# Second layer norm pipelined one group further ahead: statistics two groups early, and transposes, logits, router steps and route transposes moved earlier in the slot loop, with a padded residual buffer

A Trainium2 kernel in raw Bass, reviewed for correctness before it was run.

## The reference

~~~python
import numpy as np
import jax
import jax.numpy as jnp
def _softmax(x, axis=-1):
    return jax.nn.softmax(x, axis=axis)
def _gelu(x):
    return jax.nn.gelu(x, approximate=True)
def _silu(x):
    return jax.nn.silu(x)
def _sigmoid(x):
    return jax.nn.sigmoid(x)
def _layernorm(x, axis=-1, eps=1e-05):
    m = jnp.mean(x, axis=axis, keepdims=True)
    v = jnp.var(x, axis=axis, keepdims=True)
    return (x - m) / jnp.sqrt(v + eps)
def _scatter_add(tgt, idx, src, axis=0):
    return tgt.at[idx].add(src)
def _segment_sum(src, seg, n):
    return jax.ops.segment_sum(src, seg, n)
kernel_name = 'mk_xattn_ffn_d1_seqx_r8_ab7498'
def setup_inputs(seed: int=0):
    np.random.seed(seed)
    _w = jnp.asarray
    def _rec_inputs():
        import jax
        import jax.numpy as jnp
        _rk = jax.random.key(seed)
        x = -0.0003929 + 0.9999 * jax.random.normal(jax.random.fold_in(_rk, 1), (16, 128, 128), jnp.float32)
        _lenS = 128 - jax.random.randint(jax.random.fold_in(_rk, 7), (16,), 0, max(1, 128 // 4) + 1, jnp.int32)
        _lenS2 = 77 - jax.random.randint(jax.random.fold_in(_rk, 8), (16,), 0, max(1, 77 // 4) + 1, jnp.int32)
        _ctx_1024P = jax.random.normal(jax.random.fold_in(_rk, 11), (16, 16, 128), jnp.float32)
        _ctx_1024c = jax.random.dirichlet(jax.random.fold_in(_rk, 511), 0.3 * jnp.ones((16,), jnp.float32), (16, 77))
        _ctx_1024t = jnp.einsum('bsk,bkd->bsd', _ctx_1024c, _ctx_1024P)
        _ctx_1024t = _ctx_1024t * jax.lax.rsqrt(jnp.mean(jnp.square(_ctx_1024t)) + 1e-12) * 0.953939
        ctx_1024 = -3.05549e-07 + 0.0199987 * (_ctx_1024t + 0.3 * jax.random.normal(jax.random.fold_in(_rk, 611), (16, 77, 128), jnp.float32))
        return (x, ctx_1024)
    x, ctx_1024 = _rec_inputs()
    def _L0_xattn_setup():
        import jax, jax.numpy as jnp
        import numpy as np
        E, T, H, F = (8, 256, 128, 512)
        key = jax.random.key(seed)
        k1, k2, k3 = jax.random.split(key, 3)
        x = jax.random.normal(k1, (E, T, H), dtype=jnp.float32)
        w1 = jax.random.normal(k2, (E, F, H), dtype=jnp.float32) * 0.02
        w2 = jax.random.normal(k3, (E, F, H), dtype=jnp.float32) * 0.02
        return {'x': x, 'w1': w1, 'w2': w2}
    _L0_xattn_all = _L0_xattn_setup()
    _L0_xattn_in = {k: v for k, v in _L0_xattn_all.items() if k in ()}
    del _L0_xattn_all
    def _L0_ffn_setup():
        import jax, jax.numpy as jnp
        import numpy as np
        H = 128
        M = 64
        E = 16
        TOP_K = 2
        SCALE = 2.5
        NORM_TOPK = True
        B, S = (1, 128)
        def _moe(x, gate_w, w_gate, w_up, w_down, ws_gate, ws_up, ws_down):
            T = x.shape[0]
            shared = jax.nn.silu(x @ ws_gate) * (x @ ws_up) @ ws_down
            scores = jax.nn.sigmoid(x.astype(jnp.float32) @ gate_w.T.astype(jnp.float32))
            topk_w, topk_idx = jax.lax.top_k(scores, TOP_K)
            if NORM_TOPK and TOP_K > 1:
                topk_w = topk_w / (topk_w.sum(-1, keepdims=True) + 1e-20)
            topk_w = topk_w * SCALE
            route = jnp.zeros((T, E), topk_w.dtype).at[jnp.arange(T)[:, None], topk_idx].set(topk_w)
            g = jnp.einsum('th,ehm->etm', x, w_gate)
            u = jnp.einsum('th,ehm->etm', x, w_up)
            eo = jnp.einsum('etm,emh->eth', jax.nn.silu(g) * u, w_down)
            routed = jnp.einsum('te,eth->th', route.astype(x.dtype), eo)
            return routed + shared
        key = jax.random.key(seed)
        ks = jax.random.split(key, 8)
        std = 0.02
        return {'hidden_states': jax.random.normal(ks[0], (B, S, H), jnp.float32), 'gate_w': jax.random.normal(ks[1], (E, H), jnp.float32) * std, 'w_gate': jax.random.normal(ks[2], (E, H, M), jnp.float32) * std, 'w_up': jax.random.normal(ks[3], (E, H, M), jnp.float32) * std, 'w_down': jax.random.normal(ks[4], (E, M, H), jnp.float32) * std, 'ws_gate': jax.random.normal(ks[5], (H, M), jnp.float32) * std, 'ws_up': jax.random.normal(ks[6], (H, M), jnp.float32) * std, 'ws_down': jax.random.normal(ks[7], (M, H), jnp.float32) * std}
    _L0_ffn_all = _L0_ffn_setup()
    _L0_ffn_in = {k: v for k, v in _L0_ffn_all.items() if k in ('gate_w', 'w_gate', 'w_up', 'w_down', 'ws_gate', 'ws_up', 'ws_down')}
    del _L0_ffn_all
    return {'x': x, 'ctx_1024': ctx_1024, 'L0_ffn_gate_w': _L0_ffn_in['gate_w'], 'L0_ffn_w_gate': _L0_ffn_in['w_gate'], 'L0_ffn_w_up': _L0_ffn_in['w_up'], 'L0_ffn_w_down': _L0_ffn_in['w_down'], 'L0_ffn_ws_gate': _L0_ffn_in['ws_gate'], 'L0_ffn_ws_up': _L0_ffn_in['ws_up'], 'L0_ffn_ws_down': _L0_ffn_in['ws_down']}
def reference(x, ctx_1024, L0_ffn_gate_w, L0_ffn_w_gate, L0_ffn_w_up, L0_ffn_w_down, L0_ffn_ws_gate, L0_ffn_ws_up, L0_ffn_ws_down):
    import jax
    import jax.numpy as jnp
    def _L0_xattn_ref(x, w1, w2):
        import jax, jax.numpy as jnp
        import numpy as np
        E, T, H, F = (8, 256, 128, 512)
        h = jnp.einsum('eth,efh->etf', x, w1)
        a = jax.nn.gelu(h, approximate=True)
        return jnp.einsum('etf,efh->eth', a, w2)
    def _L0_ffn_ref(hidden_states, gate_w, w_gate, w_up, w_down, ws_gate, ws_up, ws_down):
        import jax, jax.numpy as jnp
        import numpy as np
        H = 128
        M = 64
        E = 16
        TOP_K = 2
        SCALE = 2.5
        NORM_TOPK = True
        B, S = (1, 128)
        def _moe(x, gate_w, w_gate, w_up, w_down, ws_gate, ws_up, ws_down):
            T = x.shape[0]
            shared = jax.nn.silu(x @ ws_gate) * (x @ ws_up) @ ws_down
            scores = jax.nn.sigmoid(x.astype(jnp.float32) @ gate_w.T.astype(jnp.float32))
            topk_w, topk_idx = jax.lax.top_k(scores, TOP_K)
            if NORM_TOPK and TOP_K > 1:
                topk_w = topk_w / (topk_w.sum(-1, keepdims=True) + 1e-20)
            topk_w = topk_w * SCALE
            route = jnp.zeros((T, E), topk_w.dtype).at[jnp.arange(T)[:, None], topk_idx].set(topk_w)
            g = jnp.einsum('th,ehm->etm', x, w_gate)
            u = jnp.einsum('th,ehm->etm', x, w_up)
            eo = jnp.einsum('etm,emh->eth', jax.nn.silu(g) * u, w_down)
            routed = jnp.einsum('te,eth->th', route.astype(x.dtype), eo)
            return routed + shared
        b, s, h = hidden_states.shape
        x = hidden_states.reshape(-1, h)
        out = _moe(x, gate_w, w_gate, w_up, w_down, ws_gate, ws_up, ws_down)
        return out.reshape(b, s, h)
    x = x + _L0_xattn_ref(_layernorm(x, axis=-1), ctx_1024, ctx_1024)
    x = x + _L0_ffn_ref(_layernorm(x, axis=-1), L0_ffn_gate_w, L0_ffn_w_gate, L0_ffn_w_up, L0_ffn_w_down, L0_ffn_ws_gate, L0_ffn_ws_up, L0_ffn_ws_down)
    return x
_drawn_inputs = setup_inputs
def setup_inputs(seed=0):
    import zlib
    import numpy as np
    out = dict(_drawn_inputs(seed))
    spreads = {}
    factors = {'L0_ffn_gate_w': 8.0,
     'L0_ffn_w_gate': 7.88,
     'L0_ffn_w_up': 7.844,
     'L0_ffn_w_down': 7.826,
     'L0_ffn_ws_gate': 8.0,
     'L0_ffn_ws_up': 8.0,
     'L0_ffn_ws_down': 8.0}
    for name, (base, spread) in spreads.items():
        noise = np.random.default_rng([zlib.crc32(name.encode()), seed]).standard_normal(out[name].shape)
        drawn = base * np.exp(spread * noise) if base else spread * noise
        out[name] = jnp.asarray(drawn.astype(out[name].dtype))
    for name, factor in factors.items():
        out[name] = (out[name] * factor).astype(out[name].dtype)
    return out
~~~

## The kernel before

This version passed the check below.

~~~python
from contextlib import ExitStack
import concourse.bass as bass
from concourse import mybir
def xattn_moe_kernel(nc, x, ctx_kv, ctx_t, gate_t, w_gate, w_up, w_down, ws_gu, ws_down, eye, eye16, spread01, out):
    f32 = mybir.dt.float32
    f32r = mybir.dt.float32r
    bf16 = mybir.dt.bfloat16
    ALU = mybir.AluOpType
    ACT = mybir.ActivationFunctionType
    S, B, H = x.shape
    C = ctx_kv.shape[0]
    E, M = gate_t.shape[1], ws_down.shape[0]
    GB = 4
    NG = B // GB
    T = GB * S
    PAIRS = E // 2
    SLOTS = PAIRS + 1
    WARM = [14, 2, 1, 2, 2, 2]
    LAG = 4
    GBUF = 4
    ABUF = 8
    EPS = 1e-5
    TOPK_EPS = 1e-20
    ROUTE_SCALE = 2.5
    TOP = 2
    TINY = 1e-20
    SATURATED = 20.0
    ABSENT = -3.0
    RPARTS = 3
    BN6, BN2 = 6, 2
    MAX8 = 8
    es = ExitStack()
    with es:
        def sb(name, shape, dt):
            return es.enter_context(nc.sbuf_tensor(name, shape, dt))
        def psum(name):
            return es.enter_context(nc.psum_tensor(name, [128, 512], f32))
        def sem(name):
            return es.enter_context(nc.semaphore(name))
        xs = sb("xs", [S, B, H], f32)
        cs = sb("cs", [C, B, H], f32)
        xn1 = sb("xn1", [S, B, H], f32)
        xn1T = sb("xn1T", [H, 2, GB, S], f32)
        csT = sb("csT", [H, B, C], f32)
        gel = sb("gel", [C, 2, GB, S], f32)
        xn2 = sb("xn2", [S, GB, H], f32)
        xn2T = sb("xn2T", [H, T], f32)
        xH = sb("xH", [H, B * S], f32r)
        xL = sb("xL", [H, B * S], f32r)
        wraw = sb("wraw", [H, 3, E * M], f32)
        wH = sb("wH", [H, 3, E * M], f32r)
        wL = sb("wL", [H, 3, E * M], f32r)
        shraw = sb("shraw", [H, 2 * M], f32)
        shH = sb("shH", [H, 2 * M], f32r)
        shL = sb("shL", [H, 2 * M], f32r)
        shd = sb("shd", [128, H], f32)
        shdH = sb("shdH", [128, H], f32r)
        shdL = sb("shdL", [128, H], f32r)
        gwT = sb("gwT", [H, E], f32)
        silu_s = sb("silu_s", [128, 2, T], f32)
        gated = sb("gated", [128, GBUF, T], f32)
        act = sb("act", [128, ABUF, T], f32)
        actH = sb("actH", [128, ABUF, T], f32r)
        actL = sb("actL", [128, ABUF, T], f32r)
        sh_silu = sb("sh_silu", [128, T], f32)
        sh_act = sb("sh_act", [128, T], f32)
        sh_parts = sb("sh_parts", [128, T], f32r)
        yT = sb("yT", [H, T], f32)
        st1 = sb("st1", [S, B, BN6], f32)
        mv1 = sb("mv1", [S, B, BN2], f32)
        rs1 = sb("rs1", [S, B], f32)
        ve1 = sb("ve1", [S, B], f32)
        nb1 = sb("nb1", [S, B], f32)
        st2 = sb("st2", [S, GB, BN6], f32)
        mv2 = sb("mv2", [S, GB, BN2], f32)
        rs2 = sb("rs2", [S, GB], f32)
        ve2 = sb("ve2", [S, GB], f32)
        nb2 = sb("nb2", [S, GB], f32)
        nm2 = sb("nm2", [S, GB], f32)
        epsc = sb("epsc", [S, GB], f32)
        minus1 = sb("minus1", [S, GB], f32)
        mhalf = sb("mhalf", [S, B], f32)
        SC = E + MAX8 - TOP
        above = sb("above", [S, GB, E], f32)
        near0 = sb("near0", [S, GB, E], f32)
        logit = sb("logit", [S, GB, E], f32)
        logit_c = sb("logit_c", [S, GB, E], f32)
        logit_r = sb("logit_r", [S, GB, E], f32)
        logit_silu = sb("logit_silu", [S, GB, E], f32)
        score = sb("score", [S, GB, SC], f32)
        top8 = sb("top8", [S, GB, MAX8], f32)
        top2 = sb("top2", [S, GB, MAX8], f32)
        picked = sb("picked", [S, GB, SC], f32)
        rsum = sb("rsum", [S, GB], f32)
        rinv = sb("rinv", [S, GB], f32)
        r1 = sb("r1", [S, GB, E], f32)
        r2 = sb("r2", [S, GB, E], f32)
        r3 = sb("r3", [S, GB, E], f32)
        rparts = sb("rparts", [S, GB, 128], bf16)
        routeT = sb("routeT", [RPARTS * E, T], bf16)
        spread = sb("spread", [RPARTS * E, PAIRS, 2, M], bf16)
        warm = sb("warm", [128, T // 2], f32)
        identf = sb("identf", [128, 128], f32)
        identb = sb("identb", [128, 128], bf16)
        pG = [psum("pG0"), psum("pG1")]
        pU = [psum("pU0"), psum("pU1")]
        pR = [psum("pR0"), psum("pR1")]
        pY = psum("pY")
        pA = psum("pA")
        ld_x = [sem(f"ld_x{g}") for g in range(NG)]
        ld_c0 = sem("ld_c0")
        ld_c = sem("ld_c")
        ld_ct0 = sem("ld_ct0")
        ld_ct = sem("ld_ct")
        ld_gw = sem("ld_gw")
        ld_eye = sem("ld_eye")
        ld_eye16 = sem("ld_eye16")
        ld_spread = sem("ld_spread")
        ld_sh = sem("ld_sh")
        ld_shd = sem("ld_shd")
        ld_w = [sem(f"ld_w{i}") for i in range(3)]
        pool_seq = sem("pool_seq")
        dve_seq = sem("dve_seq")
        score_pad = sem("score_pad")
        warm_in = sem("warm_in")
        mv1_ok = sem("mv1_ok")
        rs1_ok = sem("rs1_ok")
        nb1_ok = sem("nb1_ok")
        xn1_ok = sem("xn1_ok")
        xn1a_ok = sem("xn1a_ok")
        xn1_ps = sem("xn1_ps")
        xn1T_ok = sem("xn1T_ok")
        h_ps = sem("h_ps")
        gel_ok = sem("gel_ok")
        att_ps = sem("att_ps")
        x1_ok = sem("x1_ok")
        whi_ok = sem("whi_ok")
        wlo_ok = sem("wlo_ok")
        mv2_ok = sem("mv2_ok")
        rs2_ok = sem("rs2_ok")
        nb2_ok = sem("nb2_ok")
        xn2_ok = sem("xn2_ok")
        xn2_ps = sem("xn2_ps")
        xn2T_ok = sem("xn2T_ok")
        xH_ok = sem("xH_ok")
        xL_ok = sem("xL_ok")
        lg_ps = sem("lg_ps")
        logit_ok = sem("logit_ok")
        lsilu_ok = sem("lsilu_ok")
        score_ok = sem("score_ok")
        rp_ok = sem("rp_ok")
        rt_ps = sem("rt_ps")
        rt_ok = sem("rt_ok")
        gate_ps = sem("gate_ps")
        up_ps = sem("up_ps")
        r_ps = sem("r_ps")
        silu_ok = sem("silu_ok")
        gated_ok = sem("gated_ok")
        act_ok = sem("act_ok")
        shaH_ok = sem("shaH_ok")
        shaL_ok = sem("shaL_ok")
        actH_ok = sem("actH_ok")
        actL_ok = sem("actL_ok")
        y_ps = sem("y_ps")
        yT_ok = sem("yT_ok")
        yt_ps = sem("yt_ps")
        y_ok = sem("y_ok")
        st_out = sem("st_out")
        xn1T_v = [xn1T[:, i] for i in range(2)]
        gel_v = [gel[:, i] for i in range(2)]
        def sh_bank(g):
            return pU[1] if isinstance(g, int) and g == 0 else pU[0]
        def bcast(ap2, n):
            return ap2.unsqueeze(2).to_broadcast([S, GB, n])
        block = es.enter_context(nc.Block())
        @block.sync
        def _(sp):
            def load_x(b0, b1, done):
                sp.dma_start(xs[:, b0:b1, :], x[:, b0:b1, :]).then_inc(done, 16)
            load_x(0, GB, ld_x[0])
            load_x(GB, 2 * GB, ld_x[1])
            sp.dma_start(identf[:, :], eye).then_inc(ld_eye, 16)
            sp.dma_start(csT[:, 0:GB, :], ctx_t[:, 0:GB, :]).then_inc(ld_ct0, 16)
            load_x(2 * GB, 3 * GB, ld_x[2])
            sp.dma_start(cs[:, 0:GB, :], ctx_kv[:, 0:GB, :]).then_inc(ld_c0, 16)
            sp.dma_start(shraw[:, :], ws_gu).then_inc(ld_sh, 16)
            load_x(3 * GB, B, ld_x[3])
            sp.dma_start(wraw[:, 0], w_gate).then_inc(ld_w[0], 16)
            sp.dma_start(csT[:, GB:B, :], ctx_t[:, GB:B, :]).then_inc(ld_ct, 16)
            sp.dma_start(cs[:, GB:B, :], ctx_kv[:, GB:B, :]).then_inc(ld_c, 16)
            sp.dma_start(wraw[:, 1], w_up).then_inc(ld_w[1], 16)
            sp.dma_start(gwT[:, :], gate_t).then_inc(ld_gw, 16)
            sp.dma_start(identb[:, :], eye16).then_inc(ld_eye16, 16)
            sp.dma_start(spread[:, :, :, :], spread01).then_inc(ld_spread, 16)
            sp.dma_start(wraw[:, 2], w_down).then_inc(ld_w[2], 16)
            sp.dma_start(shd[0:M, :], ws_down).then_inc(ld_shd, 16)
            sp.dma_start(shd[M:2 * M, :], ws_down).then_inc(ld_shd, 16)
            def store(g):
                sp.wait_ge(y_ok, g + 1)
                sp.dma_start(out[:, bass.ds(g * GB, GB), :], xs[:, bass.ds(g * GB, GB), :]).then_inc(st_out, 16)
            with sp.Fori(0, NG) as g:
                store(g)
            sp.wait_ge(st_out, 16 * NG)
        @block.gpsimd
        def _(pool):
            seq = [0]
            def chain(ins):
                seq[0] += 1
                ins.then_inc(pool_seq, 1)
                pool.wait_ge(pool_seq, seq[0])
            pool.memset(epsc[:, :], EPS)
            pool.memset(minus1[:, :], -1.0)
            chain(pool.memset(mhalf[:, :], -0.5))
            def rstd(var, ve, rs, n, ready, at, done):
                pool.wait_ge(ready, at)
                chain(pool.tensor_scalar(ve, var, EPS, None, op0=ALU.add))
                pool.tensor_tensor(rs, ve, mhalf[:, 0:n], ALU.pow).then_inc(done, 1)
            for g in range(NG):
                b0, b1 = g * GB, (g + 1) * GB
                rstd(mv1[:, b0:b1, 1], ve1[:, b0:b1], rs1[:, b0:b1], GB, mv1_ok, g + 1, rs1_ok)
                if g == 2:
                    pool.wait_ge(rs1_ok, g + 1)
                    chain(pool.tensor_tensor(nb1[:, b0:b1], mv1[:, b0:b1, 0], rs1[:, b0:b1], ALU.mult))
                    pool.tensor_scalar(nb1[:, b0:b1], nb1[:, b0:b1], -1.0, None, op0=ALU.mult).then_inc(nb1_ok, 1)
            def w_lo(lo, raw, hi, n):
                pool.wait_ge(whi_ok, n)
                pool.tensor_tensor(lo, raw, hi.bitcast(f32), ALU.subtract).then_inc(wlo_ok, 1)
            def x_lo(g):
                pool.wait_ge(xH_ok, g + 1)
                pool.tensor_tensor(xL[:, bass.ds(g * T, T)], xn2T[:, :], xH[:, bass.ds(g * T, T)].bitcast(f32),
                                   ALU.subtract).then_inc(xL_ok, 1)
            def ln2_scales(g, count):
                pool.wait_ge(mv2_ok, g + 1)
                pool.tensor_tensor(nm2[:, :], mv2[:, :, 0], minus1[:, :], ALU.mult)
                pool.tensor_tensor(ve2[:, :], mv2[:, :, 1], epsc[:, :], ALU.add).then_inc(pool_seq, 1)
                pool.wait_ge(pool_seq, count + 1)
                pool.tensor_tensor(rs2[:, :], ve2[:, :], mhalf[:, 0:GB], ALU.pow).then_inc(rs2_ok, 1)
                pool.wait_ge(rs2_ok, g + 1)
                pool.tensor_tensor(nb2[:, :], nm2[:, :], rs2[:, :], ALU.mult).then_inc(nb2_ok, 1)
            def sh_lo(g):
                if isinstance(g, int):
                    pool.wait_ge(wlo_ok, 3)
                else:
                    pool.wait_ge(actL_ok, g * PAIRS)
                pool.wait_ge(shaH_ok, g + 1)
                pool.tensor_tensor(sh_parts[0:M, :], sh_act[M:2 * M, :], sh_parts[M:2 * M, :].bitcast(f32),
                                   ALU.subtract).then_inc(shaL_ok, 1)
                pool.wait_ge(shaL_ok, g + 1)
            def act_lo(g, k):
                i = (k - 1) % ABUF
                pool.wait_ge(actH_ok, g * PAIRS + k)
                pool.tensor_tensor(actL[:, i], act[:, i], actH[:, i].bitcast(f32), ALU.subtract).then_inc(actL_ok, 1)
            w_lo(shL[:, :], shraw[:, :], shH[:, :], 1)
            chain_before = seq[0]
            ln2_scales(0, chain_before)
            w_lo(wL[:, 0], wraw[:, 0], wH[:, 0], 2)
            w_lo(wL[:, 1], wraw[:, 1], wH[:, 1], 3)
            sh_lo(0)
            w_lo(shdL[:, :], shd[:, :], shdH[:, :], 4)
            w_lo(wL[:, 2], wraw[:, 2], wH[:, 2], 5)
            def slots(g, nxt):
                for k in range(3, SLOTS):
                    act_lo(g, k - 2)
                    if nxt and k == 3:
                        ln2_scales(g + 1, chain_before + g + 1)
                    if nxt and k == 7:
                        x_lo(g + 1)
                act_lo(g, SLOTS - 2)
                act_lo(g, SLOTS - 1)
                if nxt:
                    sh_lo(g + 1)
            with pool.Fori(0, NG - 1) as g:
                slots(g, True)
            slots(NG - 1, False)
        @block.scalar
        def _(a):
            a.wait_ge(warm_in, 1)
            a.activation(gel[0:C, 0, 0, 0:1], warm[0:C, 0:1], ACT.Gelu_apprx_tanh)
            def evac(g):
                a.wait_ge(xn1_ps, g + 1)
                a.copy(xn1T_v[g % 2], pG[g % 2][:, :].rearrange("h (b s) -> h b s", s=S)).then_inc(xn1T_ok, 1)
            def gelu(g):
                a.wait_ge(h_ps, g + 1)
                a.activation(gel_v[g % 2], pU[g % 2][0:C, :].rearrange("c (b s) -> c b s", s=S),
                             ACT.Gelu_apprx_tanh).then_inc(gel_ok, 1)
            def w_hi(hi, raw, loaded, transfers=1):
                a.wait_ge(loaded, 16 * transfers)
                a.copy(hi, raw).then_inc(whi_ok, 1)
            def ln2_apply(g, b0, b1):
                a.wait_ge(nb2_ok, g + 1)
                for b in range(b0, b1):
                    a.activation(xn2[:, b, :], xs[:, bass.ds(g * GB + b, 1), :], ACT.Identity, bias=nb2[:, b:b + 1],
                                 scale=rs2[:, b:b + 1]).then_inc(xn2_ok, 1)
            def route_evac(g):
                a.wait_ge(rt_ps, g + 1)
                a.copy(routeT[:, :], pA[0:RPARTS * E, 0:T // 2].bitcast(bf16)).then_inc(rt_ok, 1)
            def ln2_evac(g):
                a.wait_ge(xn2_ps, g + 1)
                a.copy(xn2T[:, :], pA[:, :]).then_inc(xn2T_ok, 1)
            def x_hi(g):
                a.wait_ge(xn2T_ok, g + 1)
                a.copy(xH[:, bass.ds(g * T, T)], xn2T[:, :]).then_inc(xH_ok, 1)
            def logit_silus(g):
                a.wait_ge(logit_ok, g + 1)
                a.activation(logit_silu[:, :, :], logit_c[:, :, :], ACT.Silu).then_inc(lsilu_ok, 1)
            def silu(g, k):
                a.wait_ge(gate_ps, g * SLOTS + k + 1)
                if k == 0:
                    a.activation(sh_silu[M:2 * M, :], sh_bank(g)[0:M, :], ACT.Silu).then_inc(silu_ok, 1)
                else:
                    i = (k - 1) % 2
                    a.activation(silu_s[:, i], pG[i][:, :], ACT.Silu).then_inc(silu_ok, 1)
            def act_hi(g, k):
                i = (k - 1) % ABUF
                a.wait_ge(act_ok, g * PAIRS + k)
                a.copy(actH[:, i], act[:, i]).then_inc(actH_ok, 1)
            def sh_hi(g):
                a.wait_ge(gated_ok, g * SLOTS + 1)
                a.copy(sh_parts[M:2 * M, :], sh_act[M:2 * M, :]).then_inc(shaH_ok, 1)
            def y_copy(g):
                a.wait_ge(y_ps, g + 1)
                a.copy(yT[:, :], pY[:, :]).then_inc(yT_ok, 1)
            evac(0)
            w_hi(shH[:, :], shraw[:, :], ld_sh)
            w_hi(wH[:, 0], wraw[:, 0], ld_w[0])
            gelu(0)
            evac(1)
            a.wait_ge(nb1_ok, 1)
            for b in range(2 * GB, 3 * GB):
                a.activation(xn1[:, b, :], xs[:, b, :], ACT.Identity, bias=nb1[:, b:b + 1],
                             scale=rs1[:, b:b + 1]).then_inc(xn1a_ok, 1)
            gelu(1)
            evac(2)
            w_hi(wH[:, 1], wraw[:, 1], ld_w[1])
            gelu(2)
            ln2_apply(0, 0, GB)
            evac(3)
            ln2_evac(0)
            x_hi(0)
            gelu(3)
            logit_silus(0)
            silu(0, 0)
            silu(0, 1)
            sh_hi(0)
            w_hi(shdH[:, :], shd[:, :], ld_shd, 2)
            w_hi(wH[:, 2], wraw[:, 2], ld_w[2])
            route_evac(0)
            silu(0, 2)
            def slots(g, nxt):
                for k in range(3, SLOTS):
                    if nxt and k == 5:
                        ln2_apply(g + 1, 0, GB // 2)
                    if nxt and k == 6:
                        ln2_evac(g + 1)
                    silu(g, k)
                    if nxt and k == 5:
                        ln2_apply(g + 1, GB // 2, GB)
                    if nxt and k == 7:
                        logit_silus(g + 1)
                    act_hi(g, k - 2)
                    if nxt and k == 6:
                        x_hi(g + 1)
                act_hi(g, SLOTS - 2)
                if nxt:
                    silu(g + 1, 0)
                act_hi(g, SLOTS - 1)
                if nxt:
                    route_evac(g + 1)
                    silu(g + 1, 1)
                    sh_hi(g + 1)
                    silu(g + 1, 2)
                y_copy(g)
            with a.Fori(0, NG - 1) as g:
                slots(g, True)
            slots(NG - 1, False)
        @block.vector
        def _(v):
            seq = [0]
            def chain(ins, base=0):
                seq[0] += 1
                ins.then_inc(dve_seq, 1)
                v.wait_ge(dve_seq, base + seq[0])
            v.memset(warm[:, :], 0.0).then_inc(warm_in, 1)
            v.memset(rparts[:, :, :], 0.0)
            v.memset(score[:, :, E:SC], ABSENT)
            v.memset(top2[:, :, TOP:MAX8], ABSENT).then_inc(score_pad, 1)
            def ln_apply(dst, src, mv, rs):
                return v.tensor_scalar(dst, src, mv, rs, op0=ALU.subtract, op1=ALU.mult)
            def ln1_stats(b0, b1):
                for b in range(b0, b1):
                    if b % GB == 0:
                        v.wait_ge(ld_x[b // GB], 16)
                    last = v.bn_stats(st1[:, b, :], xs[:, b, :])
                chain(last)
                for b in range(b0, b1):
                    last = v.bn_aggr(mv1[:, b, :], st1[:, b, :])
                last.then_inc(mv1_ok, 1)
            def ln1_apply(g):
                v.wait_ge(mv1_ok, g + 1)
                v.wait_ge(rs1_ok, g + 1)
                for b in range(g * GB, (g + 1) * GB):
                    ln_apply(xn1[:, b, :], xs[:, b, :], mv1[:, b, 0:1], rs1[:, b:b + 1]).then_inc(xn1_ok, 1)
            ln1_stats(0, GB)
            ln1_stats(GB, 2 * GB)
            ln1_apply(0)
            ln1_stats(2 * GB, 3 * GB)
            ln1_apply(1)
            ln1_stats(3 * GB, B)
            def residual(g):
                v.wait_ge(att_ps, g + 1)
                sl = xs[:, g * GB:(g + 1) * GB, :]
                v.tensor_tensor(sl, pR[g % 2][:, :].rearrange("s (b h) -> s b h", h=H), sl, ALU.add).then_inc(x1_ok, 1)
            def ln2_stats(g, ch):
                for b in range(GB):
                    last = v.bn_stats(st2[:, b, :], xs[:, bass.ds(g * GB + b, 1), :])
                ch(last)
            def ln2_aggregate():
                for b in range(GB):
                    last = v.bn_aggr(mv2[:, b, :], st2[:, b, :])
                last.then_inc(mv2_ok, 1)
            STEPS_BEFORE = {7: 1, 8: 2}
            STEPS_BETWEEN = {7: 2, 8: 2}
            def router_steps(g, ch):
                lg = pA[:, 0:GB * E].rearrange("s (b e) -> s b e", e=E)
                part = [rparts[:, :, c * E:(c + 1) * E] for c in range(RPARTS)]
                def bounds():
                    v.wait_ge(lg_ps, g + 1)
                    ch(v.tensor_scalar(above[:, :, :], lg, -TINY, TINY, op0=ALU.is_gt, op1=ALU.mult))
                    v.tensor_scalar(logit[:, :, :], lg, SATURATED, None, op0=ALU.min)
                    ch(v.scalar_tensor_tensor(near0[:, :, :], lg, TINY, above[:, :, :],
                                              op0=ALU.is_lt, op1=ALU.mult))
                    v.tensor_tensor(logit_c[:, :, :], near0[:, :, :], logit[:, :, :], ALU.add).then_inc(logit_ok, 1)
                def reciprocals():
                    v.wait_ge(logit_ok, g + 1)
                    ch(v.reciprocal(logit_r[:, :, :], logit_c[:, :, :]))
                def scores():
                    v.wait_ge(lsilu_ok, g + 1)
                    v.tensor_tensor(score[:, :, 0:E], logit_silu[:, :, :], logit_r[:, :, :],
                                    ALU.mult).then_inc(score_ok, 1)
                def largest():
                    v.wait_ge(score_pad, 1)
                    v.wait_ge(score_ok, g + 1)
                    for b in range(GB):
                        last = v.max(top8[:, b, :], score[:, b, 0:E])
                    ch(last)
                def first_two():
                    ch(v.tensor_copy(top2[:, :, 0:TOP], top8[:, :, 0:TOP]))
                    v.scalar_tensor_tensor(rsum[:, :], top8[:, :, 0], TOPK_EPS, top8[:, :, 1],
                                           op0=ALU.add, op1=ALU.add)
                    for b in range(GB):
                        last = v.match_replace(picked[:, b, :], top2[:, b, :], score[:, b, :], ABSENT)
                    ch(last)
                def divide():
                    v.reciprocal(rinv[:, :], rsum[:, :])
                    ch(v.scalar_tensor_tensor(r1[:, :, :], picked[:, :, 0:E], 0.0, score[:, :, 0:E],
                                              op0=ALU.is_lt, op1=ALU.mult))
                def part0():
                    v.scalar_tensor_tensor(part[0], r1[:, :, :], ROUTE_SCALE, bcast(rinv[:, :], E),
                                           op0=ALU.mult, op1=ALU.mult)
                    ch(v.scalar_tensor_tensor(r2[:, :, :], r1[:, :, :], ROUTE_SCALE, bcast(rinv[:, :], E),
                                              op0=ALU.mult, op1=ALU.mult))
                def part1():
                    v.tensor_tensor(part[1], r2[:, :, :], part[0], ALU.subtract)
                    ch(v.tensor_tensor(r3[:, :, :], r2[:, :, :], part[0], ALU.subtract))
                def part2():
                    v.tensor_tensor(part[2], r3[:, :, :], part[1], ALU.subtract).then_inc(rp_ok, 1)
                return [bounds, reciprocals, scores, largest, first_two, divide, part0, part1, part2]
            def gate_up(g, k):
                v.wait_ge(silu_ok, g * SLOTS + k + 1)
                if k == 0:
                    v.tensor_tensor(sh_act[M:2 * M, :], sh_bank(g)[M:2 * M, :], sh_silu[M:2 * M, :],
                                    ALU.mult).then_inc(gated_ok, 1)
                else:
                    i = (k - 1) % 2
                    v.wait_ge(up_ps, g * PAIRS + k)
                    v.tensor_tensor(gated[:, (k - 1) % GBUF], pU[i][:, :], silu_s[:, i], ALU.mult).then_inc(gated_ok, 1)
            def apply_route(g, k):
                i, j = (k - 1) % 2, (k - 1) % ABUF
                v.wait_ge(r_ps, g * PAIRS + k)
                v.wait_ge(gated_ok, g * SLOTS + k + 1)
                v.tensor_tensor(act[:, j], pR[i][:, :], gated[:, (k - 1) % GBUF], ALU.mult).then_inc(act_ok, 1)
            def out_add(g):
                v.wait_ge(yt_ps, g + 1)
                sl = xs[:, bass.ds(g * GB, GB), :]
                v.tensor_tensor(sl, pA[:, :].rearrange("s (b h) -> s b h", h=H), sl, ALU.add).then_inc(y_ok, 1)
            residual(0)
            v.wait_ge(x1_ok, 1)
            ln2_stats(0, chain)
            ln2_aggregate()
            ln1_apply(3)
            residual(1)
            v.wait_ge(xH_ok, 1)
            v.tensor_tensor(xL[:, 0:T], xn2T[:, :], xH[:, 0:T].bitcast(f32), ALU.subtract).then_inc(xL_ok, 1)
            residual(2)
            for step in router_steps(0, chain):
                step()
            gate_up(0, 0)
            residual(3)
            gate_up(0, 1)
            gate_up(0, 2)
            apply_route(0, 1)
            apply_route(0, 2)
            v.wait_ge(x1_ok, NG)
            before = seq[0]
            PER = 10
            def slots(g, nxt):
                seq[0] = before
                def ch(ins):
                    chain(ins, g * PER)
                steps = iter(router_steps(g + 1, ch)) if nxt else iter(())
                def router(n):
                    for _ in range(n):
                        step = next(steps, None)
                        if step:
                            step()
                if nxt:
                    ln2_stats(g + 1, ch)
                for k in range(3, SLOTS):
                    if k >= 7:
                        router(STEPS_BEFORE[k])
                    gate_up(g, k)
                    if nxt and k == 3:
                        ln2_aggregate()
                    if k >= 7:
                        router(STEPS_BETWEEN[k])
                    if k > 3:
                        apply_route(g, k - 1)
                apply_route(g, SLOTS - 1)
                router(99)
                if nxt:
                    assert seq[0] == before + PER, seq[0] - before
                    gate_up(g + 1, 0)
                    gate_up(g + 1, 1)
                    gate_up(g + 1, 2)
                    apply_route(g + 1, 1)
                    apply_route(g + 1, 2)
                out_add(g)
            with v.Fori(0, NG - 1) as g:
                slots(g, True)
            slots(NG - 1, False)
        @block.tensor
        def _(pe):
            def transposes1(g):
                if g >= 2:
                    pe.wait_ge(xn1T_ok, g - 1)
                for b in range(GB):
                    if g == 2:
                        pe.wait_ge(xn1a_ok, b + 1)
                    else:
                        pe.wait_ge(xn1_ok, (g if g < 2 else 2) * GB + b + 1)
                    last = pe.transpose(pG[g % 2][:, b * S:(b + 1) * S], xn1[:, g * GB + b, :], identf[:, :])
                last.then_inc(xn1_ps, 1)
            def attend(g):
                if g <= 1:
                    pe.wait_ge(ld_ct if g else ld_ct0, 16)
                pe.wait_ge(xn1T_ok, g + 1)
                if g >= 2:
                    pe.wait_ge(gel_ok, g - 1)
                for b in range(GB):
                    last = pe.matmul(pU[g % 2][0:C, b * S:(b + 1) * S], csT[:, g * GB + b, :],
                                     xn1T_v[g % 2][:, b, :], start=True, stop=True)
                last.then_inc(h_ps, 1)
            def attend_out(g):
                if g <= 1:
                    pe.wait_ge(ld_c if g else ld_c0, 16)
                pe.wait_ge(gel_ok, g + 1)
                if g >= 2:
                    pe.wait_ge(x1_ok, g - 1)
                for b in range(GB):
                    last = pe.matmul(pR[g % 2][:, b * H:(b + 1) * H], gel_v[g % 2][:, b, :], cs[:, g * GB + b, :],
                                     start=True, stop=True)
                last.then_inc(att_ps, 1)
            def ln2_transposes(g):
                for b in range(GB):
                    pe.wait_ge(xn2_ok, g * GB + b + 1)
                    last = pe.transpose(pA[:, b * S:(b + 1) * S], xn2[:, b, :], identf[:, :])
                last.then_inc(xn2_ps, 1)
            def logits(g):
                pe.wait_ge(xn2T_ok, g + 1)
                for b in range(GB):
                    last = pe.matmul(pA[:, b * E:(b + 1) * E], xn2T[:, b * S:(b + 1) * S], gwT[:, :],
                                     start=True, stop=True)
                last.then_inc(lg_ps, 1)
            def route_transposes(g):
                pe.wait_ge(rp_ok, g + 1)
                pAb = pA[:, 0:T // 2].bitcast(bf16)
                for b in range(GB):
                    last = pe.transpose(pAb[:, b * S:(b + 1) * S], rparts[:, b, :], identb[:, :])
                last.then_inc(rt_ps, 1)
            def three(dst, hi, lo, g):
                th, tl = xH[:, bass.ds(g * T, T)], xL[:, bass.ds(g * T, T)]
                pe.matmul(dst, hi, th, start=True, stop=False)
                pe.matmul(dst, hi, tl, start=False, stop=False)
                return pe.matmul(dst, lo, th, start=False, stop=True)
            def up_gate(g, k, waits=True, between=None, route=True):
                if k == 0:
                    if waits:
                        pe.wait_ge(gated_ok, g * SLOTS - 1)
                    pe.wait_ge(xL_ok, g + 1)
                    three(sh_bank(g)[:, :], shH[:, :], shL[:, :], g).then_inc(gate_ps, 1)
                    return
                q, i = k - 1, (k - 1) % 2
                c0 = q * 2 * M
                if k >= 2 and waits:
                    pe.wait_ge(gated_ok, g * SLOTS + k - 1)
                three(pG[i][:, :], wH[:, 0, c0:c0 + 2 * M], wL[:, 0, c0:c0 + 2 * M], g).then_inc(gate_ps, 1)
                if between:
                    between()
                if k == 1 and waits:
                    pe.wait_ge(gated_ok, g * SLOTS + 1)
                three(pU[i][:, :], wH[:, 1, c0:c0 + 2 * M], wL[:, 1, c0:c0 + 2 * M], g).then_inc(up_ps, 1)
                if route:
                    spread_route(g, k, waits)
            def spread_route(g, k, waits=True):
                if k == 1:
                    pe.wait_ge(rt_ok, g + 1)
                if waits:
                    pe.wait_ge(act_ok, g * PAIRS + k - 2)
                else:
                    pe.wait_ge(x1_ok, NG - 2 + k)
                pe.matmul(pR[(k - 1) % 2][:, :], spread[:, k - 1].rearrange("e a m -> e (a m)"), routeT[:, :],
                          start=True, stop=True).then_inc(r_ps, 1)
            def down(g, k, waits=True, direct=False):
                if k == 0:
                    pe.wait_ge(wlo_ok, 4)
                    pe.wait_ge(shaL_ok, g + 1)
                    pe.matmul(pY[:, :], shdH[:, :], sh_parts[:, :], start=True, stop=False)
                    pe.matmul(pY[:, :], shdL[M:2 * M, :], sh_parts[M:2 * M, :], start=False, stop=False)
                    return
                i, c0 = (k - 1) % ABUF, (k - 1) * H
                if direct:
                    pe.wait_ge(act_ok, g * PAIRS + k)
                    pe.matmul(pY[:, :], wraw[:, 2, c0:c0 + H], act[:, i], start=False, stop=True).then_inc(y_ps, 1)
                    return
                dH, dL = wH[:, 2, c0:c0 + H], wL[:, 2, c0:c0 + H]
                if k == 1:
                    pe.wait_ge(wlo_ok, 5)
                pe.wait_ge(actH_ok, g * PAIRS + k)
                pe.matmul(pY[:, :], dH, actH[:, i], start=False, stop=False)
                pe.matmul(pY[:, :], dL, actH[:, i], start=False, stop=False)
                pe.wait_ge(actL_ok, g * PAIRS + k)
                last = pe.matmul(pY[:, :], dH, actL[:, i], start=False, stop=(k == SLOTS - 1))
                if k == SLOTS - 1:
                    last.then_inc(y_ps, 1)
            def out_transposes(g):
                pe.wait_ge(yT_ok, g + 1)
                for b in range(GB):
                    last = pe.transpose(pA[:, b * H:(b + 1) * H], yT[:, b * S:(b + 1) * S], identf[:, :])
                last.then_inc(yt_ps, 1)
            zero16 = warm[:, :].bitcast(bf16)
            def keep_warm(n):
                for _ in range(n):
                    pe.matmul(pY[:, :], zero16[:, 0:128], zero16, start=True, stop=True)
            pe.wait_ge(warm_in, 1)
            keep_warm(WARM[0])
            pe.wait_ge(ld_eye, 16)
            transposes1(0)
            keep_warm(WARM[1])
            attend(0)
            transposes1(1)
            keep_warm(WARM[2])
            attend_out(0)
            attend(1)
            keep_warm(WARM[3])
            transposes1(2)
            attend_out(1)
            attend(2)
            transposes1(3)
            attend_out(2)
            ln2_transposes(0)
            attend(3)
            pe.wait_ge(ld_gw, 16)
            logits(0)
            keep_warm(WARM[4])
            pe.wait_ge(wlo_ok, 1)
            pe.wait_ge(gel_ok, NG)
            up_gate(0, 0, waits=False)
            attend_out(3)
            pe.wait_ge(wlo_ok, 3)
            up_gate(0, 1, waits=False, route=False)
            pe.wait_ge(ld_eye16, 16)
            route_transposes(0)
            keep_warm(WARM[5])
            pe.wait_ge(ld_spread, 16)
            spread_route(0, 1, waits=False)
            pe.wait_ge(gated_ok, 1)
            up_gate(0, 2, waits=False)
            def slots(g, nxt):
                for k in range(3, SLOTS):
                    up_gate(g, k, between=(lambda: logits(g + 1)) if nxt and k == 6 else None)
                    if k >= LAG:
                        down(g, k - LAG)
                    if nxt and k == 5:
                        ln2_transposes(g + 1)
                if nxt:
                    up_gate(g + 1, 0)
                    down(g, SLOTS - LAG)
                    up_gate(g + 1, 1, between=lambda: down(g, SLOTS - 3), route=False)
                    route_transposes(g + 1)
                    down(g, SLOTS - 2)
                    spread_route(g + 1, 1)
                    up_gate(g + 1, 2, between=lambda: down(g, SLOTS - 1))
                    out_transposes(g)
                else:
                    down(g, SLOTS - LAG)
                    down(g, SLOTS - 3)
                    down(g, SLOTS - 2)
                    down(g, SLOTS - 1, direct=True)
                    out_transposes(g)
            with pe.Fori(0, NG - 1) as g:
                slots(g, True)
            slots(NG - 1, False)
def kernel(x, ctx_1024, L0_ffn_gate_w, L0_ffn_w_gate, L0_ffn_w_up, L0_ffn_w_down, L0_ffn_ws_gate, L0_ffn_ws_up,
           L0_ffn_ws_down):
    import ml_dtypes
    import numpy as np
    import concourse.bacc as bacc
    from concourse import mybir as mb
    from concourse.bass_utils import run_bass_kernel_spmd
    x, ctx = np.asarray(x), np.asarray(ctx_1024)
    w_gate, w_up, w_down = (np.asarray(w) for w in (L0_ffn_w_gate, L0_ffn_w_up, L0_ffn_w_down))
    E, H, M = w_gate.shape
    PARTS = 3
    spread01 = np.tile(np.repeat(np.eye(E), M, axis=1), (PARTS, 1)).reshape(PARTS * E, E // 2, 2, M)
    laid_out = {
        "x": x.transpose(1, 0, 2),
        "ctx_kv": ctx.transpose(1, 0, 2),
        "ctx_t": ctx.transpose(2, 0, 1),
        "gate_t": np.asarray(L0_ffn_gate_w).T,
        "w_gate": w_gate.transpose(1, 0, 2).reshape(H, E * M),
        "w_up": w_up.transpose(1, 0, 2).reshape(H, E * M),
        "w_down": w_down.reshape(E // 2, 2 * M, H).transpose(1, 0, 2).reshape(2 * M, E // 2 * H),
        "ws_gu": np.concatenate([np.asarray(L0_ffn_ws_gate), np.asarray(L0_ffn_ws_up)], axis=1),
        "ws_down": np.asarray(L0_ffn_ws_down),
        "eye": np.eye(128, dtype=np.float32),
        "eye16": np.eye(128).astype(ml_dtypes.bfloat16),
        "spread01": spread01.astype(ml_dtypes.bfloat16),
    }
    nc = bacc.Bacc("TRN2", target_bir_lowering=False, num_devices=1)
    arrays, args = {}, []
    for name, a in laid_out.items():
        a = np.ascontiguousarray(a)
        arrays[f"in_{name}"] = a
        args.append(nc.dram_tensor(f"in_{name}", a.shape, mb.dt.from_np(a.dtype), kind="ExternalInput").ap())
    B, S, _ = x.shape
    args.append(nc.dram_tensor("out_dram", (S, B, H), mb.dt.float32, kind="ExternalOutput").ap())
    xattn_moe_kernel(nc, *args)
    r = run_bass_kernel_spmd(nc, [arrays], core_ids=[0])
    return r.results[0]["out_dram"].transpose(1, 0, 2)
~~~

## The change

The change takes the second layer norm and the router off the critical path at each group boundary. Statistics for group g + 2 are now computed during group g, so scale and bias are ready when the next trip begins; `xs` gains one zeroed group so that the last trip's look-ahead has something to read. With that lead, ScalarE applies the norm at slot 3, TensorE transposes and computes logits at slot 4, and the router steps spread over slots 5 to 8. The route transposes can then go ahead of the next group's first routed gate and up products.

~~~diff
--- before.py
+++ after.py
@@ -36,9 +36,9 @@
         def psum(name):
             return es.enter_context(nc.psum_tensor(name, [128, 512], f32))
         def sem(name):
             return es.enter_context(nc.semaphore(name))
-        xs = sb("xs", [S, B, H], f32)
+        xs = sb("xs", [S, B + GB, H], f32)
         cs = sb("cs", [C, B, H], f32)
         xn1 = sb("xn1", [S, B, H], f32)
         xn1T = sb("xn1T", [H, 2, GB, S], f32)
         csT = sb("csT", [H, B, C], f32)
@@ -135,8 +135,9 @@
         att_ps = sem("att_ps")
         x1_ok = sem("x1_ok")
         whi_ok = sem("whi_ok")
         wlo_ok = sem("wlo_ok")
+        pad_ok = sem("pad_ok")
         mv2_ok = sem("mv2_ok")
         rs2_ok = sem("rs2_ok")
         nb2_ok = sem("nb2_ok")
         xn2_ok = sem("xn2_ok")
@@ -209,8 +210,9 @@
                 ins.then_inc(pool_seq, 1)
                 pool.wait_ge(pool_seq, seq[0])
             pool.memset(epsc[:, :], EPS)
             pool.memset(minus1[:, :], -1.0)
+            pool.memset(xs[:, B:B + GB, :], 0.0).then_inc(pad_ok, 1)
             chain(pool.memset(mhalf[:, :], -0.5))
             def rstd(var, ve, rs, n, ready, at, done):
                 pool.wait_ge(ready, at)
                 chain(pool.tensor_scalar(ve, var, EPS, None, op0=ALU.add))
@@ -228,9 +230,11 @@
             def x_lo(g):
                 pool.wait_ge(xH_ok, g + 1)
                 pool.tensor_tensor(xL[:, bass.ds(g * T, T)], xn2T[:, :], xH[:, bass.ds(g * T, T)].bitcast(f32),
                                    ALU.subtract).then_inc(xL_ok, 1)
-            def ln2_scales(g, count):
+            def ln2_scales(g, count, first=False):
+                if not first:
+                    pool.wait_ge(xn2_ok, g * GB)
                 pool.wait_ge(mv2_ok, g + 1)
                 pool.tensor_tensor(nm2[:, :], mv2[:, :, 0], minus1[:, :], ALU.mult)
                 pool.tensor_tensor(ve2[:, :], mv2[:, :, 1], epsc[:, :], ALU.add).then_inc(pool_seq, 1)
                 pool.wait_ge(pool_seq, count + 1)
@@ -251,20 +255,21 @@
                 pool.wait_ge(actH_ok, g * PAIRS + k)
                 pool.tensor_tensor(actL[:, i], act[:, i], actH[:, i].bitcast(f32), ALU.subtract).then_inc(actL_ok, 1)
             w_lo(shL[:, :], shraw[:, :], shH[:, :], 1)
             chain_before = seq[0]
-            ln2_scales(0, chain_before)
+            ln2_scales(0, chain_before, True)
             w_lo(wL[:, 0], wraw[:, 0], wH[:, 0], 2)
             w_lo(wL[:, 1], wraw[:, 1], wH[:, 1], 3)
             sh_lo(0)
             w_lo(shdL[:, :], shd[:, :], shdH[:, :], 4)
             w_lo(wL[:, 2], wraw[:, 2], wH[:, 2], 5)
+            ln2_scales(1, chain_before + 1)
             def slots(g, nxt):
                 for k in range(3, SLOTS):
                     act_lo(g, k - 2)
-                    if nxt and k == 3:
-                        ln2_scales(g + 1, chain_before + g + 1)
-                    if nxt and k == 7:
+                    if nxt and k == 5:
+                        ln2_scales(g + 2, chain_before + g + 2)
+                    if nxt and k == 6:
                         x_lo(g + 1)
                 act_lo(g, SLOTS - 2)
                 act_lo(g, SLOTS - 1)
                 if nxt:
@@ -347,19 +352,19 @@
             route_evac(0)
             silu(0, 2)
             def slots(g, nxt):
                 for k in range(3, SLOTS):
-                    if nxt and k == 5:
+                    if nxt and k == 3:
                         ln2_apply(g + 1, 0, GB // 2)
+                    silu(g, k)
+                    if nxt and k == 3:
+                        ln2_apply(g + 1, GB // 2, GB)
+                    if nxt and k == 4:
+                        ln2_evac(g + 1)
                     if nxt and k == 6:
-                        ln2_evac(g + 1)
-                    silu(g, k)
-                    if nxt and k == 5:
-                        ln2_apply(g + 1, GB // 2, GB)
-                    if nxt and k == 7:
                         logit_silus(g + 1)
                     act_hi(g, k - 2)
-                    if nxt and k == 6:
+                    if nxt and k == 5:
                         x_hi(g + 1)
                 act_hi(g, SLOTS - 2)
                 if nxt:
                     silu(g + 1, 0)
@@ -417,10 +422,10 @@
             def ln2_aggregate():
                 for b in range(GB):
                     last = v.bn_aggr(mv2[:, b, :], st2[:, b, :])
                 last.then_inc(mv2_ok, 1)
-            STEPS_BEFORE = {7: 1, 8: 2}
-            STEPS_BETWEEN = {7: 2, 8: 2}
+            STEPS_BEFORE = [0, 0, 0, 0, 0, 0, 1, 1, 2]
+            STEPS_BETWEEN = [0, 0, 0, 0, 0, 1, 1, 1, 1]
             def router_steps(g, ch):
                 lg = pA[:, 0:GB * E].rearrange("s (b e) -> s b e", e=E)
                 part = [rparts[:, :, c * E:(c + 1) * E] for c in range(RPARTS)]
                 def bounds():
@@ -500,8 +505,11 @@
             gate_up(0, 2)
             apply_route(0, 1)
             apply_route(0, 2)
             v.wait_ge(x1_ok, NG)
+            v.wait_ge(pad_ok, 1)
+            ln2_stats(1, chain)
+            ln2_aggregate()
             before = seq[0]
             PER = 10
             def slots(g, nxt):
                 seq[0] = before
@@ -512,18 +520,16 @@
                     for _ in range(n):
                         step = next(steps, None)
                         if step:
                             step()
-                if nxt:
-                    ln2_stats(g + 1, ch)
                 for k in range(3, SLOTS):
-                    if k >= 7:
-                        router(STEPS_BEFORE[k])
+                    if nxt and k == 4:
+                        ln2_stats(g + 2, ch)
+                    router(STEPS_BEFORE[k])
                     gate_up(g, k)
-                    if nxt and k == 3:
+                    if nxt and k == 4:
                         ln2_aggregate()
-                    if k >= 7:
-                        router(STEPS_BETWEEN[k])
+                    router(STEPS_BETWEEN[k])
                     if k > 3:
                         apply_route(g, k - 1)
                 apply_route(g, SLOTS - 1)
                 router(99)
@@ -686,20 +692,19 @@
             pe.wait_ge(gated_ok, 1)
             up_gate(0, 2, waits=False)
             def slots(g, nxt):
                 for k in range(3, SLOTS):
-                    up_gate(g, k, between=(lambda: logits(g + 1)) if nxt and k == 6 else None)
+                    up_gate(g, k, between=(lambda: ln2_transposes(g + 1)) if nxt and k == 4 else None)
                     if k >= LAG:
                         down(g, k - LAG)
-                    if nxt and k == 5:
-                        ln2_transposes(g + 1)
+                    if nxt and k == 4:
+                        logits(g + 1)
                 if nxt:
                     up_gate(g + 1, 0)
                     down(g, SLOTS - LAG)
-                    up_gate(g + 1, 1, between=lambda: down(g, SLOTS - 3), route=False)
                     route_transposes(g + 1)
+                    up_gate(g + 1, 1, between=lambda: down(g, SLOTS - 3))
                     down(g, SLOTS - 2)
-                    spread_route(g + 1, 1)
                     up_gate(g + 1, 2, between=lambda: down(g, SLOTS - 1))
                     out_transposes(g)
                 else:
                     down(g, SLOTS - LAG)
~~~

## The check

The check is the build for the chip, then a run in the instruction-level simulator with its race detector on. The run must end, and the outputs must be finite and agree with the reference within bounds. The ways it can end:

A. it passes
B. a data race: two accesses to the same memory (SBUF, PSUM or DRAM) that nothing orders, a PSUM bank conflict among them
C. a semaphore race: a wait that different increments can meet, or an increment or clear that is not ordered with a wait and can change what the wait sees
D. deadlock or hang: instructions wait on each other for ever, whether the build finds the cycle, the simulator stops, or the run times out
E. NaN or inf turns up in an output or on the way
F. wrong values: finite, but they differ from the reference by more than the check allows
G. a read of memory that was never written or still holds another tile's data, or an access out of bounds
H. the build refuses the kernel: no space, an operand or instruction that the hardware rules do not allow, or a check of the builder such as low-precision accumulation
I. the chip stops the program with an error

## The review, before the run

**PSUM bank `pA`, the riskiest buffer.** It holds in turn the layer norm transposes, logits, route transposes and output transposes. VectorE ends each trip with `gate_up(g + 1, 0..2)`, `apply_route(g + 1, 1..2)`, then `out_add(g)`, which reads all of `pA`. The next PE write of `pA` is `ln2_transposes` in the following trip.

- Before the change, that write came after `up_gate(g, 5)`, whose `pe.wait_ge(gated_ok, g * SLOTS + k - 1)` needs 9g + 4. `gate_up(g, k)` makes increment 9g + k + 1, so 9g + 4 is `gate_up(g, 3)`, which VectorE issues after `out_add(g - 1)`. That wait ordered the two.
- Now the write is the `between` of `up_gate(g, 4)`, whose wait is only 9g + 3, i.e. `gate_up(g, 2)`. VectorE issues that before `out_add(g - 1)`. For g = 1, the wait is for 12; `gate_up(1, 2)` supplies 12, then two `apply_route` calls, then `out_add(0)`.

Other waits that could order it:
- `spread_route(g, 3)` needs `act_ok` 8g + 1, supplied by `apply_route(g, 1)`, also before `out_add(g - 1)`. `spread_route(g, 4)` comes after the `between`, and its 8g + 2 is also too early.
- `xn2_ok` comes from ScalarE's `ln2_apply(g + 1)` at slot 3. ScalarE there has waited on `y_ps`, `nb2_ok` and `gate_ps`. `nb2_ok` g + 2 is met by the pool in trip g - 1 (or its prologue), from statistics taken before `out_add(g - 1)`.
- `y_ok` is waited on only by the sync engine. Each engine's `Fori` is its own, and the code shows no barrier between engines.

So at g = 1 and g = 2 nothing orders VectorE's read of `pA` before PE's overwrite. Six or more 512-column matmuls lie between, so timing may hide it, but it is an unordered read and write of the same bank. The Trainium skill's PSUM page says different engines on one bank and quadrant must be kept apart by a semaphore. This place deserves the least trust.

**Rest of `pA`.**
- `logits` follow `xn2T_ok`.
- `bounds` follows `lg_ps`.
- `route_transposes` follows `rp_ok`, after `bounds` on VectorE.
- `out_transposes` follows `spread_route(g + 1, 1)`, which waited `rt_ok`. Safe.

**`mv2`.** `ln2_aggregate` for g + 2 follows `gate_up(g, 4)`, which waits `silu_ok` 9g + 5. ScalarE reaches that only after `nb2_ok` g + 2, so the pool has read the old values. The prologue's second aggregate is ordered through `xH_ok`. Safe.

**`rs2`, `nb2`.** The new `pool.wait_ge(xn2_ok, g * GB)` covers the previous apply; the largest value is 16, reached in trip 2. Safe.

**Counts.**
- `pool_seq` waits are chain_before + 1, + 2, then g + 3, matching the increments.
- `dve_seq` still takes 10 per trip, one for statistics and nine for the router; `before` is captured after the extra prologue step.
- The router's nine steps are issued as 1, 2, 2, 3 over slots 5 to 8, then `part2`. Safe.

**Pad.** `xs` has 20 groups of columns; the last look-ahead reads 16 to 19, zeroed by the pool and ordered by `pad_ok`. Variance 0 plus `EPS` keeps the power finite. SBUF grows by 2 KiB per partition and fits.

**`xn2T`, `xn2`, `rparts`, `routeT`.** `ln2_evac(g + 1)` follows PE's `xL_ok` wait for g + 1; `xn2` is protected by `xn2_ps`. `rparts` is protected by `r_ps`, and `routeT` by `rt_ps` after `spread_route(g, 8)`. Safe.

**Deadlock.** At slot 4 PE sends the gate product, then waits for `xn2_ok` from ScalarE's slot 3; ScalarE's evacuation then waits for PE. `route_transposes` waits on `part2`, which of PE's work needs none later than `spread_route(g, 8)`. No cycle found.

**Numerics.** The arithmetic is unchanged.

Chances: A 9%, B 83%, C 2%, D 2%, E 1%, F 1%, G 1%, H 1%, I 0%.

Forecast: B

## The result

The version failed with a data race.

~~~text
PsumBankConflict: PSUM bank conflict (core 0): PE WRITE(pA) and the earlier DVE READ(pA) both use PSUM bank 7, partitions 0-31, and nothing orders them: the earlier instruction is DVE instruction #146 and engine PE is only synchronized with DVE instructions through #144. Two engines may not access one 2048-byte PSUM bank within the same 32-partition quadrant at the same time, reads included and whether or not their bytes overlap (here partitions 0-127 on DVE and 0-127 on PE): the bank is one single-ported RAM per partition and the hardware does not arbitrate. On trn2 the NEFF runs to completion and NRT reports TRAINIUM_NC_ERROR_TYPE_PSUM_COLLISION (NRT_EXEC_COMPLETED_WITH_ERR, code 1004), a colliding read can return corrupted data and a colliding Activation or DVE write is mostly dropped; measured for every pairing of a PE write, an Activation read or write and a DVE read or write in one block, clean across quadrants and across banks. Order the two with a semaphore wait, or put them on different banks. (neuron-cc's scheduler fences such pairs, in a pass concourse does not run; Tile serializes the accesses to each PSUM bank.)
Prior Instruction I-812 : DVE TensorTensor out=[dt.float32@xs_set:R[DVE_tmp_819][[2560, 128], [1, 512]]] in=[dt.float32@pA_set:[[512, 128], [1, 512]], dt.float32@xs_set:R[DVE_tmp_819][[2560, 128], [1, 512]]] op=AluOpType.add  update:S[y_ok]++1
Current Instruction I-1059 :  PE Matmult wait:S[xn2_ok]>=R[PE_tmp_1056] out=[dt.float32@pA_set:[[512, 128], [1, 128]]] in=[dt.float32@identf_set:[[128, 128], [1, 128]], dt.float32@xn2_set:[[512, 128], [1, 128]]] start_tensor_calc=True stop_tensor_calc=True is_transpose=True tile_size=(128, 128) tile_position=(0, 0) 
~~~

## The repair

A later version passed the same check. Against the failing version:

~~~diff
--- before.py
+++ after.py
@@ -576,7 +576,9 @@
                     last = pe.matmul(pR[g % 2][:, b * H:(b + 1) * H], gel_v[g % 2][:, b, :], cs[:, g * GB + b, :],
                                      start=True, stop=True)
                 last.then_inc(att_ps, 1)
-            def ln2_transposes(g):
+            def ln2_transposes(g, before=None):
+                if before is not None:
+                    pe.wait_ge(gated_ok, before * SLOTS + 4)
                 for b in range(GB):
                     pe.wait_ge(xn2_ok, g * GB + b + 1)
                     last = pe.transpose(pA[:, b * S:(b + 1) * S], xn2[:, b, :], identf[:, :])
@@ -693,7 +695,7 @@
             up_gate(0, 2, waits=False)
             def slots(g, nxt):
                 for k in range(3, SLOTS):
-                    up_gate(g, k, between=(lambda: ln2_transposes(g + 1)) if nxt and k == 4 else None)
+                    up_gate(g, k, between=(lambda: ln2_transposes(g + 1, g)) if nxt and k == 4 else None)
                     if k >= LAG:
                         down(g, k - LAG)
                     if nxt and k == 4:
~~~

## Which parts matter

Each of these was run through the same check:

- only the part of the repair at lines 579 to 579 (from `def ln2_transposes(g):`) of the failing version: failed with a data race, as before

## Why

**The fault.** `pA` is one PSUM bank with several uses. `out_add(g)` on VectorE reads all of it at the end of trip g, and the next PE write to it is `ln2_transposes` in trip g + 1. The change moved that write from after slot 5 into the middle of slot 4:

`up_gate(g, k, between=(lambda: ln2_transposes(g + 1)) if nxt and k == 4 else None)`

No line ever waited explicitly for `out_add` here. The old order was a side effect of waits placed for other data. One was `pe.wait_ge(gated_ok, g * SLOTS + k - 1)` in `up_gate`. At k = 5 it needs 9g + 4, which `gate_up(g, 3)` supplies, and VectorE issues that after `out_add(g - 1)`. At k = 4 it needs only 9g + 3, which `gate_up(g, 2)` supplies, and VectorE issues that before `out_add(g - 1)`.

Two more routes gave the same order before the change, and both were lost as well. `spread_route(g, 5)` waited for `act_ok` 8g + 3, from `apply_route(g, 3)`; the last one before the transposes is now `spread_route(g, 3)`. And `xn2_ok` led back through `nb2_ok` and `mv2_ok` to the `ln2_aggregate()` for group g + 1, which VectorE issued in trip g, after `out_add(g - 1)`; those statistics are now taken in trip g - 1 or the prologue.

**The tool's numbers.** Counting VectorE's compute instructions from 1, without waits:

- Before the loop there are 97: 4 memsets, 40 for the first norm up to `ln1_apply(1)` with the last statistics, 15 from `residual(0)` to the `xL` subtraction, 24 for `residual(2)` and the router, 6 up to `apply_route(0, 2)`, and 8 for the new look-ahead statistics.
- Trip 0 reaches `part2` at #140.
- `gate_up(1, 0..2)` are #141 to #143.
- `apply_route(1, 1)` and `apply_route(1, 2)` are #144 and #145.
- `out_add(0)` is #146, the add from `pA` into `xs` that updates `y_ok` in the message.

In trip 1, PE reaches its transposes having waited for `gated_ok` 12, which is #143, and in `spread_route(1, 3)` for `act_ok` 9, which is #144. That is the message: synchronized through #144, while the reader is #146. The `xn2_ok` wait on the transpose no longer helps. ScalarE makes `xn2` from `xs`, `nb2` and `rs2`, and the statistics behind those were taken before `out_add(0)`.

**The repair.** `pe.wait_ge(gated_ok, before * SLOTS + 4)` restores 9g + 4. For g = 1 that is 13, supplied by `gate_up(1, 3)`, the first VectorE instruction after `out_add(0)`. When it has completed, the earlier read in the same in-order queue is over. This is a real order between the two engines, by a semaphore and count that were among those that protected the bank in the version before the change.

The two sites work together. The part at line 579 was run alone and failed as before. Without the changed call, `before` stays `None` and no wait is emitted. The call `ln2_transposes(g + 1, g)` switches the wait on. By itself it would pass two arguments to a function that takes one (not run). The prologue's `ln2_transposes(0)` rightly passes no second argument, since no `out_add` precedes it. Nothing in the repair is unrelated to the fault.

A wait on `y_ok` for at least g before the transposes would name the reader directly and should also serve (not run).

**Not settled.** The runs do not show whether the read and the write would have overlapped in time, nor what the added wait costs in speed.

## On a chip

It could do harm: the Trainium skill's PSUM page says the hardware does not arbitrate when PE writes a bank and quadrant that VectorE is reading, but ends the run with status 1004, and colliding readers mostly get wrong data. Here that would be the data added into `xs` and stored as the output. Whether the two overlap on a chip depends on timing that nothing shown measures.

## The review in hindsight

The forecast was right, and the review named the pair of accesses that the tool reported.

The deciding step was to ask what had kept `out_add` and the next `ln2_transposes` apart before the move, then recompute that wait for the new slot: 9g + 4 at slot 5 against 9g + 3 at slot 4. It then placed `gate_up(1, 2)`, the two `apply_route` calls and `out_add(0)` in VectorE's order, and saw that the wait for 12 is met too early. It named one of the three waits that gave the old order; its check of the other two semaphores in the new code made the verdict hold.

It also closed the other routes by which order could have come: `act_ok` 8g + 1 from `spread_route(g, 3)`, `xn2_ok` through ScalarE, and `y_ok`, on which only the sync engine waits. The `act_ok` step gives exactly the tool's "synchronized with DVE instructions through #144". It did not let the matmuls in between stand in for a semaphore. The repair puts back the very count that the review named.

## What to carry to other kernels

When an instruction that writes a shared PSUM bank moves earlier in a software pipeline, find the last reader of that bank and every wait that ordered the two, then recompute each at the new place. The order may rest on unrelated waits whose value depends on the slot number, or whose supplier the same change moves earlier, so it can be lost without any wait being deleted. For each candidate wait, trace the supplier back to an instruction on the reader's engine, and place that before or after the reader in the reader's own queue. Intervening work on the writing engine is not an order.
